# A change to a kernel

A Trainium2 kernel in raw Bass. Each change is traced through the code before it is run; then its result is given, and at the end why.

## The inputs

From the reference program:

~~~python
kernel_name = 'mk_conv_attn_hybrid_d4_conv_nhwc1024_r4_fd8e2f'
~~~

The reference program's inputs, by name, type and shape:

~~~text
x: float32 [8, 16, 16, 256]
L0_conv_w_qkv0: float32 [256, 768]
L0_conv_w_out0: float32 [256, 256]
L0_conv_w_qkv1: float32 [256, 768]
L0_conv_w_out1: float32 [256, 256]
L1_conv_qkv_w: float32 [256, 768]
L1_conv_qkv_b: float32 [768]
L1_conv_proj_w: float32 [256, 256]
L1_conv_proj_b: float32 [256]
L1_conv_rel_pos_h: float32 [111, 16]
L1_conv_rel_pos_w: float32 [55, 16]
L2_attn_wq: float32 [256, 256]
L2_attn_bq: float32 [256]
L2_attn_wk: float32 [256, 256]
L2_attn_bk: float32 [256]
L2_attn_wv: float32 [256, 256]
L2_attn_bv: float32 [256]
L2_attn_wo: float32 [256, 256]
L2_attn_bo: float32 [256]
L2_attn_gamma: float32 [256]
L2_attn_beta: float32 [256]
L2_ffn_Wg: float32 [8, 256]
L2_ffn_gate_bank: float32 [8, 256, 256]
L2_ffn_up_bank: float32 [8, 256, 256]
L2_ffn_down_bank: float32 [8, 256, 256]
L3_attn_w_attn: float32 [256, 768]
L3_attn_b_attn: float32 [768]
L3_attn_w_proj: float32 [256, 256]
L3_attn_b_proj: float32 [256]
L3_ffn_Wg: float32 [8, 256]
L3_ffn_routing_bias: float32 [8]
L3_ffn_W1: float32 [8, 682, 256]
L3_ffn_W2: float32 [8, 682, 256]
L3_ffn_W3: float32 [8, 256, 682]
L3_ffn_Ws1: float32 [682, 256]
L3_ffn_Ws2: float32 [682, 256]
L3_ffn_Ws3: float32 [256, 682]
~~~

## The kernel

This version passes the check below. Parts that the changes do not touch are left out, as marked.

~~~python
from contextlib import ExitStack
import concourse.bass as bass
import numpy as np
from concourse import mybir
F32, R32, BF16 = mybir.dt.float32, mybir.dt.float32r, mybir.dt.bfloat16
ALU = mybir.AluOpType
ACT = mybir.ActivationFunctionType
AX = mybir.AxisListType
P = 128
IMAGES, SIDE, D = 8, 16, 256
SEQ = SIDE * SIDE
TOKENS = IMAGES * SEQ
TILES = TOKENS // P
KD = D // P
HEADS, DH = 16, 16
BLOCK = 512
# ... lines 17 to 21 left out
ROW = D + 4
TOP, PACK4 = 4, 2 * P
PAIRS = [(0, 0), (1, 0), (2, 0), (0, 1), (1, 1), (0, 2)]
STACK = len(PAIRS) * DH
SHIFT = 2
RING = 3
class Phase:
    def __init__(self, nc, name):
        self.nc, self.name, self.ctx, self.sems = nc, name, ExitStack(), []
    def sem(self, name):
        s = self.ctx.enter_context(self.nc.semaphore(f"{self.name}_{name}"))
        self.sems.append(s)
        return s
    def sbuf(self, name, shape, dt=F32):
        return self.ctx.enter_context(self.nc.sbuf_tensor(f"{self.name}_{name}", shape, dt))
# ... lines 37 to 48 left out
        self.eng, self.sem, self.n = eng, sem, 0
# ... lines 50 to 56 left out
        last = eng.matmul(out, lhs(a, k), rhs(b, k), start=i == 0, stop=i == len(terms) - 1)
# ... lines 58 to 60 left out
        last = eng.matmul(out, lhs(k), rhs(k), start=k == 0, stop=k == n_k - 1)
# ... lines 62 to 68 left out
def normalise(nc, G, name, norm, loads=(), splits=(), rests=True, stats_there=False, eps=1e-5):
    X, U, RT, ident, ps = G["X"], G["U"], G["RT"], G["ident"], G["psum"]
# ... lines 71 to 85 left out
        src = X if gn else U
# ... lines 87 to 176 left out
class Stacks:
    def __init__(self, nc, G, name, kind):
        self.kind, self.phase = kind, Phase(nc, name)
        sb, sem = self.phase.sbuf, self.phase.sem
# ... lines 181 to 185 left out
    def load(self, eng, scr, b, j, i):
        part = PAIRS[i][j]
        src = scr[part, :, bass.ds(b * SEQ, SEQ)].rearrange("(h c) t -> c h t", c=DH)
        r = slice(i, i + len(PAIRS) * (DH - 1) + 1, len(PAIRS))
        dst = self.staged[r, j, :, :] if self.kind == "rows" else (self.q, self.k)[j][r, b % RING, :, :]
        eng.dma_start(dst, src).then_inc(self.stacked, 16)
    def load_v(self, eng, scr_v, b):
        for h in range(HEADS):
            src = scr_v[bass.ds(b * SEQ, SEQ), h * DH:(h + 1) * DH].rearrange("(g s) d -> s g d", s=DH)
            eng.dma_start(self.v_rows[(h % 8) * DH:(h % 8 + 1) * DH, b % 2, h // 8, :, :], src).then_inc(self.v_loaded, 16)
def project(nc, G, name, jobs, scr_v=None, stacks=None):
    RT, QF, KF, ps = G["RT"], G["QF"], G["KF"], G["psum"]
    with Phase(nc, name) as ph:
# ... lines 199 to 224 left out
        with nc.Block() as block:
            @block.sync
            def _(sp):
                for n in range(STEPS):
                    _, _, vt, scr_q, scr_k, block = part_of(n)
                    tokens = slice(block * BLOCK, (block + 1) * BLOCK)
# ... lines 231 to 252 left out
            def _(pe):
                for n in range(STEPS):
                    W = part_of(n)[0]["raw"]
# ... lines 256 to 274 left out
            def _(act):
                for n in range(STEPS):
                    W = part_of(n)[0]
# ... lines 278 to 290 left out
            def _(dve):
                def turn_block(n):
# ... lines 293 to 295 left out
                    for h in range(2):
                        b = 2 * block + h
                        src = RT[:, :, b * SEQ:(b + 1) * SEQ].rearrange("p k (y x) -> p k x y", x=SIDE)
# ... lines 299 to 329 left out
def attend(nc, G, name, kind, vt, scr_q, scr_k, wo, bo=None, stacks=None, scr_v=None, scr_r=None, by_columns=False, stats=False):
    X, U, ident, ps, masks = G["X"], G["U"], G["ident"], G["psum"], G["mask"]
    softmax, rel, rows = kind != "linear", kind == "rel", kind == "rows"
    K = STACK + SHIFT if softmax else STACK
    PR = 8
    UNITS = 16
# ... lines 336 to 339 left out
    with Phase(nc, name) as ph:
        QS = ph.sbuf("q_stack", [P, RING, HEADS, SEQ], BF16) if rows else stacks.q
# ... lines 342 to 358 left out
        S = {n: ph.sem(n) for n in names}
# ... lines 360 to 374 left out
        def load_stack(eng, b, which, with_rel, pairs=range(len(PAIRS))):
# ... lines 376 to 378 left out
            if with_rel:
                for i in range(6):
                    src = scr_r[i, :, bass.ds(b * SEQ, SEQ)].rearrange("(h c) t -> c h t", c=DH)
                    eng.dma_start(RL[spread(i), b % RING, :, :], src).then_inc(S["stacked"], 16)
        with nc.Block() as block:
            @block.sync
            def _(sp):
# ... lines 386 to 402 left out
                def place_max(b, half):
# ... lines 404 to 406 left out
                    for part in range(2):
                        row = QS[STACK + part:STACK + part + 1, b % RING, half * 8:half * 8 + 8, :]
# ... lines 409 to 577 left out
            def _(act):
                act.sem_inc(S["cr_ready"], 1)
                act.sem_inc(S["ct_ready"], 1)
                def copy_context(b, half):
# ... lines 582 to 585 left out
                    if rows:
                        src = bank.rearrange("p (g a s) -> p a g s", a=4, s=DH)
                        dst = CR[:, :, half * P:(half + 1) * P].rearrange("p a (g s) -> p a g s", s=DH)
                        act.activation(dst, src, ACT.Copy).then_inc(S["cr_ready"], 1)
                    elif by_columns:
                        for a in range(2):
                            src = bank[:, a * SEQ:(a + 1) * SEQ].rearrange("p (x y) -> p x y", y=SIDE)
# ... lines 593 to 623 left out
            def _(dve):
# ... lines 625 to 647 left out
                def mask(b, u):
# ... lines 649 to 651 left out
                def normalise_context(b, t):
                    dve.wait_ge(S["c_turned"], index(b, 2, t + 2))
                    src = ps[:, 5 + t, :].rearrange("p (h e) -> p h e", e=32)
# ... lines 655 to 662 left out
                def add_out(b):
# ... lines 664 to 667 left out
                    if stats:
                        dve.wait_ge(S["x_ready"], b + 2)
                        for t in range(2):
                            row = G["stats"][:, bass.ds(2 * b + t, 1), :].rearrange("p o n -> p (o n)")
                            src = (U if rows else X)[:, bass.ds(2 * b + t, 1), :].rearrange("p o n -> p (o n)")
# ... lines 673 to 716 left out
            def _(pool):
                def copy_v(b, quad):
# ... lines 719 to 724 left out
                    else:
                        src = vt[:, bass.ds(2 * b, 2), 4 * quad * DH:4 * (quad + 1) * DH]
# ... lines 727 to 748 left out
def attend_linear(nc, G, name, vt, scr_q, scr_k, wo, by_columns=False):
    X, ps, masks = G["X"], G["psum"], G["mask"]
    RING = 3
    PAIRS_OF = HEADS // 2
    HALF = HEADS // 2
    with Phase(nc, name) as ph:
        QS = ph.sbuf("q_stack", [P, RING, HEADS, SEQ], BF16)
# ... lines 756 to 763 left out
        S = {n: ph.sem(n) for n in names}
        per_stack = 16 * len(PAIRS)
        def load_stack(eng, b, j):
            for i, pair in enumerate(PAIRS):
                r = slice(i, i + len(PAIRS) * (DH - 1) + 1, len(PAIRS))
                src = (scr_q, scr_k)[j][pair[j], :, bass.ds(b * SEQ, SEQ)].rearrange("(h c) t -> c h t", c=DH)
# ... lines 770 to 774 left out
        with nc.Block() as block:
# ... lines 776 to 786 left out
            def _(pe):
                def scores(b, p):
# ... lines 789 to 794 left out
                    for u in range(2):
                        for t in range(2):
                            tokens = slice(t * P, (t + 1) * P)
# ... lines 798 to 864 left out
            def _(pool):
# ... lines 866 to 868 left out
                for b in range(IMAGES):
                    for half in range(2):
                        if b >= 2:
                            pool.wait_ge(S["pv_done"], 2 * (b - 2) + half + 1)
                        src = vt[:, 2 * b:2 * b + 2, half * P:(half + 1) * P].rearrange("p t (h s d) -> p t h s d", s=2, d=DH)
# ... lines 874 to 878 left out
def relative(nc, G, name, rel_h, rel_w, scr_r):
    QF, ps = G["QF"], G["psum"]
    with Phase(nc, name) as ph:
# ... lines 882 to 887 left out
        zeroed, done, ready = ph.sem("zeroed"), ph.sem("done"), ph.sem("ready")
        placed = [ph.sem(f"placed{axis}") for axis in range(2)]
        part1, rest1, part2, part3 = (ph.sem(s) for s in ("part1", "rest1", "part2", "part3"))
        spilled = [ph.sem(f"spilled{i}") for i in range(SLOTS)]
        UNITS = [(axis, t) for axis in range(2) for t in range(KD)]
        HALVES = 2 * len(UNITS)
# ... lines 894 to 903 left out
        with nc.Block() as block:
            @block.sync
            def _(sp):
                sp.wait_ge(zeroed, 2)
                for axis, table in enumerate((rel_h, rel_w)):
                    for j in range(8):
                        rows = slice(j * DH, (j + 1) * DH)
                        sp.dma_start(T[rows, axis, :, rows], table).then_inc(placed[axis], 16)
# ... lines 912 to 916 left out
                for s in spilled:
                    sp.wait_ge(s, 16 * HALVES // SLOTS)
            @block.tensor
            def _(pe):
                for u, (axis, t) in enumerate(UNITS):
                    pe.wait_ge(placed[axis], 16 * 8)
                    for g in range(4):
# ... lines 924 to 929 left out
                        last.then_inc(done, 1)
            @block.scalar
            def _(act):
                for u, (axis, t) in enumerate(UNITS):
                    if u >= 2:
                        act.wait_ge(rest1, 2 * (u - 1))
                    for g in range(4):
                        act.wait_ge(done, 4 * u + g + 1)
                        src = ps[:, 4 * (u % 2) + g, :].rearrange("p (q b o) -> p q b o", b=IMAGES, o=SIDE)
# ... lines 939 to 942 left out
            def _(dve):
# ... lines 944 to 957 left out
                finish(HALVES - 1)
            @block.gpsimd
            def _(pool):
                pool.memset(T[:, 1].rearrange("p q m -> p (q m)"), 0.0).then_inc(zeroed, 1)
                for c in range(HALVES):
# ... lines 963 to 966 left out
def route(nc, G, name, wg, bias, n_exp, top, first_col, softmax, scr_g=None, packs=None, pack=PACK, halves=True):
    RT, GW, ident, ps = G["RT"], G["GW"], G["ident"], G["psum"]
    with Phase(nc, name) as ph:
        WG = ph.sbuf("wg", [P, KD, n_exp])
        BG = ph.sbuf("bias", [P, n_exp])
        LT = ph.sbuf("logits_t", [n_exp, TOKENS])
# ... lines 973 to 976 left out
        MK = ph.sbuf("mask", [P, TILES, n_exp])
        MX = ph.sbuf("max", [P, TILES])
        EX = ph.sbuf("exp", [P, TILES, n_exp])
        loaded, done, ready, turned, chain, shifted, exped = (
            ph.sem(s) for s in ("loaded", "done", "ready", "turned", "chain", "shifted", "exped"))
        w_lo, x_hi, x_lo = (ph.sem(s) for s in ("w_lo", "x_hi", "x_lo"))
        gates_made, gates_turned, gates_ready, spilled = (
# ... lines 984 to 989 stand in the diff
            SO = ph.sbuf("slots", [P, TILES, n_exp])
            PK = ph.sbuf("picked", [P, TILES, n_exp])
            SF = ph.sbuf("slots_by_rank", [P, top, TILES])
# ... lines 993 to 995 left out
        GT = ph.sbuf("gates_t", [cols, TOKENS]) if scr_g is not None else None
        full = [P, TILES, n_exp, n_exp]
        with nc.Block() as block:
# ... lines 999 to 1008 left out
            def _(pe):
                pe.wait_ge(loaded, 16 * (1 + (bias is not None)))
                for n in range(BLOCKS):
# ... lines 1012 to 1014 left out
                    last.then_inc(done, 1)
                pe.wait_ge(ready, BLOCKS)
                for t in range(TILES):
                    last = pe.transpose(ps[:, 4, t * n_exp:(t + 1) * n_exp], LT[:, t * P:(t + 1) * P],
                                        ident[0:n_exp, 0:n_exp])
# ... lines 1020 to 1026 stand in the diff
                        pe.matmul(ps[:, 5, t * n_exp:n], G["ones"][:], mask[:, 0:n - t * n_exp], start=False, stop=t == TILES - 1)
                    pe.matmul(ps[:, 6, 0:n], G["ones"][:], mask, start=True, stop=True).then_inc(counted, 1)
                if scr_g is not None:
                    pe.wait_ge(gates_made, 1)
# ... lines 1031 to 1036 left out
            def _(act):
                for n in range(BLOCKS):
                    act.wait_ge(done, n + 1)
# ... lines 1040 to 1048 left out
            def _(dve):
# ... lines 1050 to 1057 left out
                if bias is not None:
                    link(dve.tensor_tensor(L[:], L[:], BG[:].unsqueeze(1).to_broadcast([P, TILES, n_exp]), ALU.add))
# ... lines 1060 to 1064 left out
                before = G["before"][:, 0:n_exp, 0:n_exp].unsqueeze(1).to_broadcast(full)
                link(dve.tensor_tensor(EQ[:], EQ[:], before, ALU.mult))
                link(dve.tensor_tensor(CMP[:], CMP[:], EQ[:], ALU.add))
# ... lines 1068 to 1073 stand in the diff
                    of_pack = G["count"][:, 0:packs].unsqueeze(2).to_broadcast([P, packs, n_exp])
                    link(dve.tensor_reduce(N8[:], ps[:, 6, 0:TILES * n_exp].rearrange("p (t e) -> p e t", e=n_exp), AX.X, ALU.add))
                    most = TOKENS // pack
                    link(dve.scalar_tensor_tensor(FULL[:], N8[:].unsqueeze(2).to_broadcast([P, n_exp, most]), 1.0 / pack,
                                                  G["count"][:, 0:most].unsqueeze(1).to_broadcast([P, n_exp, most]),
                                                  ALU.mult, ALU.is_gt))
                    link(dve.tensor_reduce(C8[:], FULL[:], AX.X, ALU.add))
                    link(dve.tensor_tensor(SQ[:], C8[:].unsqueeze(1).to_broadcast([P, n_exp, n_exp]),
                                           G["before"][:, 0:n_exp, 0:n_exp], ALU.mult))
                    link(dve.tensor_reduce(B8[:], SQ[:], AX.X, ALU.add))
                    link(dve.scalar_tensor_tensor(SO[:], B8[:].unsqueeze(1).to_broadcast(each), float(pack),
                                                  ps[:, 5, 0:TILES * n_exp].rearrange("p (t e) -> p t e", e=n_exp),
                                                  ALU.mult, ALU.add))
                    for k in range(top):
                        link(dve.scalar_tensor_tensor(PK[:], RK[:], float(k), SO[:], ALU.is_equal, ALU.mult))
                        link(dve.tensor_reduce(SF[:, k, :], PK[:], AX.X, ALU.add))
                    link(dve.tensor_copy(G["slots"][:], SF[:]))
                    link(dve.tensor_tensor(C8[:], C8[:], B8[:], ALU.add))
                    link(dve.tensor_tensor(PE[:], of_pack, C8[:].unsqueeze(1).to_broadcast([P, packs, n_exp]), ALU.is_ge))
                    link(dve.tensor_reduce(EF[:], PE[:], AX.X, ALU.add))
                    link(dve.tensor_scalar(EF[:], EF[:], float(n_exp - 1), float(first_col), ALU.min, ALU.add))
# ... lines 1095 to 1098 left out
                if not softmax:
                    link(dve.tensor_copy(dst, MK[:]))
                    return
                link(dve.tensor_reduce(MX[:], L[:], AX.X, ALU.max))
# ... lines 1103 to 1117 left out
def shared(nc, G, name, w, n_exp, n_h, n_rest, rest, scr_g, scr_x, packs):
    X, U, RT, GW, ps = G["X"], G["U"], G["RT"], G["GW"], G["psum"]
# ... lines 1120 to 1127 left out
    UX = G["x_rows"]
# ... lines 1129 to 1132 left out
    def tiles(e):
# ... lines 1134 to 1138 left out
    with Phase(nc, name) as ph:
# ... lines 1140 to 1144 left out
        S = {n: ph.sem(n) for n in names}
        numbered, scattered = ph.sem("numbered"), ph.sem("scattered")
        ids = ph.sbuf("ids", [P, TILES], mybir.dt.int32)
# ... lines 1148 to 1153 left out
        with nc.Block() as block:
            @block.sync
            def _(sp):
                sp.dma_start(WR[:], w[n_exp]).then_inc(S["loaded"], 16)
                per_tile = P // rest
                for e in range(n_exp):
                    m, j = divmod(e, per_tile)
                    end = P if j == per_tile - 1 or e == n_exp - 1 else (j + 1) * rest
                    row = scr_g[e:e + 1, :].rearrange("o n -> (o n)").partition_broadcast(end - j * rest)
                    sp.dma_start(gates_of(m)[j * rest:end], row).then_inc(S["gates_loaded"], 16)
                sp.wait_ge(scattered, 16 * TOP * TILES)
            @block.tensor
            def _(pe):
# ... lines 1167 to 1173 left out
                def use_hidden(e, r, n, m):
                    s = slot(e, n, m)
                    pe.wait_ge(S["g_lo"], tile(e, n, m) + 1)
                    for t in range(TT):
                        if m == 0:
                            pe.wait_ge(S["added"], (e * BLOCKS + n) * TT + t + 1)
# ... lines 1180 to 1182 left out
                        last.then_inc(S["used"], 1)
# ... lines 1184 to 1202 left out
            def _(act):
                def steps(e, r, n, splits):
                    for m in range(tiles(e)):
# ... lines 1206 to 1209 left out
                        if m == LAG - 1 and splits:
                            if not (isinstance(e, int) and e == 0):
                                act.wait_ge(S["used"], e * (BLOCKS * n_h * TT))
# ... lines 1213 to 1221 left out
            def _(dve):
                dve.sem_inc(S["hidden"], 2)
                dve.sem_inc(S["added"], TT)
                def add_out(e, n):
                    column = 0 if n_rest and is_last(e) else e
                    for t in range(TT):
                        dve.wait_ge(S["used"], (tile(e, n, tiles(e) - 1)) * TT + t + 1)
                        x, gate = X[:, n * TT + t, :], GW[:, n * TT + t, bass.ds(column, 1)]
                        dve.scalar_tensor_tensor(x, ps[:, 4 + t, 0:D], gate, x, ALU.mult, ALU.add).then_inc(S["added"], 1)
                def steps(e, n, before):
                    first = before is None
                    for m in range(tiles(e)):
                        c, s = tile(e, n, m), slot(e, n, m)
                        dve.wait_ge(S["silu"], c + 1)
                        if not first or m >= 2:
                            dve.wait_ge(S["g_lo"], c - 1)
# ... lines 1238 to 1245 left out
                        if not first or m >= 2:
                            dve.wait_ge(S["used"], (c - 1) * TT)
# ... lines 1248 to 1254 left out
                        steps(e, n, (e, n - 1))
                expert(0, 0)
                expert(1, 1)
# ... lines 1258 to 1264 stand in the diff
                pool.tensor_copy(UX[:, :, D + 1], G["gate_of_rank"][:, 0, :]).then_inc(numbered, 1)
                pool.wait_ge(numbered, 4)
                pool.wait_ge(G["emptied"], 16)
                def scatter(i):
# ... lines 1269 to 1277 stand in the diff
                def steps(e, r, n, splits):
                    for m in range(tiles(e)):
                        s = slot(e, n, m)
                        pool.wait_ge(S["g_hi"], tile(e, n, m) + 1)
                        pool.tensor_tensor(GS[:, 1, s], GF[:, s], GS[:, 0, s], ALU.subtract).then_inc(S["g_lo"], 1)
                        if m == LAG - 1 and splits:
                            pool.wait_ge(S["w_hi"], e * PARTS + n + 1)
                            q = slice(n * PART, (n + 1) * PART)
                            pool.tensor_tensor(WS[:, 1 - r, 1, q], WR[:, q], WS[:, 1 - r, 0, q],
                                               ALU.subtract).then_inc(S["w_split"], 1)
                        scatter(2 * tile(e, n, m))
                        scatter(2 * tile(e, n, m) + 1)
# ... lines 1290 to 1294 left out
def streamed(nc, G, name, w, n_h, packs, scr_x, scr_y, out):
    X, ident, ps = G["X"], G["ident"], G["psum"]
    UP = 2 * KD * P
# ... lines 1298 to 1304 stand in the diff
        SU = ph.sbuf("up_split", [P, 2, 2, WU], R32)
        SD = ph.sbuf("down_split", [P, 2, 2, WD], R32)
        XT = ph.sbuf("x_pack", [P, RINGX, HALVES, ROW])
        XS = ph.sbuf("x_split", [P, 2, 2, KD, PACK4], R32)
        SL = ph.sbuf("silu", [P, 2, PACK4])
        hidden = ps[:, 3, 0:PACK4]
        GS = ph.sbuf("hidden_split", [P, 2, 2, PACK4], R32)
# ... lines 1312 to 1324 stand in the diff
            return SU[:, r, a, o:o + P]
        def down(r, a, m):
            return SD[:, r, a, m * D:(m + 1) * D]
# ... lines 1328 to 1333 left out
        with nc.Block() as block:
            @block.sync
            def _(sp):
                def load_weights(i):
                    r = i % 2
                    e = sp.value_load(G["pack_expert"][0:1, i:i + 1], min_val=0, max_val=w.shape[0] - 1)
                    row = w[bass.ds(e, 1)].rearrange("o p n -> (o p) n")
                    if i >= 2:
                        sp.wait_ge(S["up_lo"], (i - 1) * n_h)
                    sp.dma_start(RU[:, r], row[:, 0:WU]).then_inc(up_loaded[r], 16)
                    if i >= 2:
                        sp.wait_ge(S["down_lo"], (i - 1) * n_h)
                    sp.dma_start(RD[:, r], row[:, WU:WU + WD]).then_inc(down_loaded[r], 16)
                def load_x(i):
                    if i >= RINGX:
                        sp.wait_ge(S["x_turned"], i - RINGX + 1)
                        sp.wait_ge(S["id_ready"], 2 * HALVES * (i - RINGX + 1))
                    src = scr_x[i * PACK4:(i + 1) * PACK4, :].rearrange("(j p) d -> p j d", p=P)
                    sp.dma_start(XT[:, i % RINGX], src).then_inc(x_loaded[i % RINGX], 16)
                load_x(0)
                load_weights(0)
# ... lines 1355 to 1382 stand in the diff
                    pe.wait_ge(x_loaded[i % RINGX], 16 * (i // RINGX + 1))
                    if i:
                        pe.wait_ge(S["x_lo"], i)
                    for j in range(HALVES):
# ... lines 1387 to 1401 left out
                def use_hidden(i, m):
                    c = i * n_h + m
                    pe.wait_ge(S["g_lo"], c + 1)
                    pe.wait_ge(S["down_lo"], c + 1)
                    if m == 0 and i >= 2:
                        pe.wait_ge(S["y_ready"], i - 1)
                    for t in range(HALVES):
# ... lines 1409 to 1411 left out
                    last.then_inc(S["used"], 1)
# ... lines 1413 to 1424 left out
            def _(act):
# ... lines 1426 to 1437 left out
                def high_down(i, m):
# ... lines 1439 to 1441 left out
                    if i >= 2:
                        act.wait_ge(S["used"], (i - 2) * n_h + m + 1)
# ... lines 1444 to 1447 left out
                for i in range(packs):
                    for m in range(n_h):
# ... lines 1450 to 1458 left out
                        if c >= 2:
                            act.wait_ge(S["used"], c - 1)
# ... lines 1461 to 1464 left out
            def _(dve):
# ... lines 1466 to 1468 left out
                def low_down(i, m):
                    r, q = i % 2, slice(m * D, (m + 1) * D)
                    dve.wait_ge(S["down_hi"], i * n_h + m + 1)
                    dve.tensor_tensor(SD[:, r, 1, q], RD[:, r, q], SD[:, r, 0, q], ALU.subtract).then_inc(S["down_lo"], 1)
# ... lines 1473 to 1479 stand in the diff
                    last.then_inc(S["y_ready"], 1)
                low_x(0)
                for i in range(packs):
                    for m in range(n_h):
                        c = i * n_h + m
                        dve.wait_ge(S["silu"], c + 1)
                        if c:
                            dve.wait_ge(S["g_lo"], c)
# ... lines 1488 to 1490 left out
                            low_x(i + 1)
                        dve.wait_ge(S["g_hi"], c + 1)
                        dve.tensor_tensor(GS[:, 1, c % 2], hidden, GS[:, 0, c % 2], ALU.subtract).then_inc(S["g_lo"], 1)
# ... lines 1494 to 1506 stand in the diff
                    r = i % 2
                    pool.wait_ge(S["up_hi"], i * n_h + m + 1)
                    pool.tensor_tensor(tile_of(SU[:, r, 1], m), tile_of(RU[:, r], m), tile_of(SU[:, r, 0], m), ALU.subtract).then_inc(S["up_lo"], 1)
                def take_ids(i):
                    pool.wait_ge(x_loaded[i % RINGX], 16 * (i // RINGX + 1))
                    for j in range(HALVES):
                        pool.tensor_copy(ID[:, i, j], XT[:, i % RINGX, j, D:D + 1]).then_inc(S["id_ready"], 1)
                        pool.tensor_copy(GT[:, i, j], XT[:, i % RINGX, j, D + 1:D + 2]).then_inc(S["id_ready"], 1)
# ... lines 1515 to 1523 stand in the diff
                take_ids(1)
                for i in range(packs):
# ... lines 1526 to 1535 stand in the diff
    X, U, UX, W, ident, ps = G["X"], G["U"], G["x_rows"], G["w_all"], G["ident"], G["psum"]
    n_h = hidden // P
    UP = 2 * KD * hidden
    TURN, TAKE = 1, 2
    with Phase(nc, name) as ph:
        RINGX, AHEAD = 8, 5
        XT = ph.sbuf("x_pack", [P, RINGX, ROW])
# ... lines 1543 to 1546 left out
        Y = ph.sbuf("y_pack", [P, 3, D])
        ID = ph.sbuf("token_of_slot", [P, packs, 1], mybir.dt.uint32)
        scattered = [ph.sem(f"scattered{i}") for i in range(TILES)]
        x_loaded, y_stored = [ph.sem(f"x_loaded{r}") for r in range(RINGX)], [ph.sem(f"y_stored{r}") for r in range(3)]
        back = [ph.sem(f"back{i}") for i in range(4)]
        names = ["x_turned", "x_ready", "up_done", "silu", "hidden", "h_turned", "h_ready", "down_done", "y_ready", "id_ready",
                 "added", "stats"]
        S = {n: ph.sem(n) for n in names}
# ... lines 1555 to 1562 left out
        with nc.Block() as block:
            @block.sync
            def _(sp):
                def load_x(i):
                    if i >= RINGX:
                        sp.wait_ge(S["x_turned"], i - RINGX + 1)
                        sp.wait_ge(S["id_ready"], i - RINGX + 1)
                    sp.dma_start(XT[:, i % RINGX], scr_x[i * PACK:(i + 1) * PACK, :]).then_inc(x_loaded[i % RINGX], 16)
                for done in scattered:
                    sp.wait_ge(done, 16)
                for i in range(packs):
                    load_x(i)
                for r in range(3):
                    sp.wait_ge(y_stored[r], 16 * ((packs + 2 - r) // 3))
                for c in range(4):
                    tokens = slice(c * BLOCK, (c + 1) * BLOCK)
                    sp.dma_start(U[:, 4 * c:4 * c + 4, :], scr_y[tokens, :].rearrange("(t p) d -> p t d", p=P)).then_inc(back[c], 16)
            @block.tensor
            def _(pe):
# ... lines 1582 to 1605 left out
                def use_hidden(i):
                    pe.wait_ge(S["h_ready"], i + 1)
                    if i >= 2:
                        pe.wait_ge(S["y_ready"], i - 1)
# ... lines 1610 to 1645 left out
            def _(dve):
                for i in range(packs + TAKE):
# ... lines 1648 to 1652 left out
                    if i >= TAKE:
                        j = i - TAKE
                        dve.wait_ge(S["down_done"], j + 1)
                        if j >= 3:
                            dve.wait_ge(y_stored[j % 3], 16 * (j // 3))
                        dve.tensor_copy(Y[:, j % 3], out_bank(j)).then_inc(S["y_ready"], 1)
                for t in range(TILES):
                    dve.wait_ge(back[t // 4], 16)
                    dve.tensor_tensor(X[:, t, :], X[:, t, :], U[:, t, :], ALU.add).then_inc(S["added"], 1)
                    if stats:
                        dve.wait_ge(S["added"], t + 1)
                        dve.bn_stats(G["stats"][:, t, :], X[:, t, :]).then_inc(S["stats"], 1)
            @block.gpsimd
            def _(pool):
                pool.wait_ge(G["emptied"], 16)
                for t in range(TILES):
                    slot = bass.IndirectOffsetOnAxis(ap=G["slots"][:, 0, t:t + 1], axis=0)
                    pool.indirect_dma_start(scr_x, slot, UX[:, t, :], None, bounds_check=packs * PACK - 1,
                                            oob_is_err=False).then_inc(scattered[t], 16)
                def take_ids(i):
                    pool.wait_ge(x_loaded[i % RINGX], 16 * (i // RINGX + 1))
                    pool.tensor_copy(ID[:, i], XT[:, i % RINGX, D:D + 1]).then_inc(S["id_ready"], 1)
                for i in range(AHEAD):
                    take_ids(i)
                for i in range(packs):
                    if i + AHEAD < packs:
                        take_ids(i + AHEAD)
                    pool.wait_ge(S["id_ready"], i + 1)
                    pool.wait_ge(S["y_ready"], i + 1)
                    token = bass.IndirectOffsetOnAxis(ap=ID[:, i, :], axis=0)
                    pool.indirect_dma_start(scr_y, token, Y[:, i % 3, :], None, bounds_check=TOKENS - 1,
                                            oob_is_err=False).then_inc(y_stored[i % 3], 16)
def program(nc, A, out):
    scr = {n: nc.dram_tensor(f"scr_{n}", [3, D, TOKENS], BF16, kind="Internal").ap() for n in ("q0", "k0", "q1", "k1")}
    scr["r"] = nc.dram_tensor("scr_r", [6, D, TOKENS], BF16, kind="Internal").ap()
    scr["g"] = nc.dram_tensor("scr_g", [9, TOKENS], F32, kind="Internal").ap()
    packs2 = TOKENS // PACK + ROUTED - 1
# ... lines 1690 to 1696 stand in the diff
        def sb(name, shape, dt=F32):
            return ctx.enter_context(nc.sbuf_tensor(name, shape, dt))
# ... lines 1699 to 1711 stand in the diff
                def _(sp):
                    sp.dma_start(X[:], A["x"].rearrange("b (t y) x c -> (y x) (b t) c", t=2)).then_inc(loaded, 16)
                    sp.dma_start(G["ident"][:], A["c_ident"]).then_inc(loaded, 16)
                    sp.dma_start(G["group_avg"][:], A["c_group"]).then_inc(loaded, 16)
                    sp.dma_start(G["mask"][:], A["c_mask"]).then_inc(loaded, 16)
                    for i in range(len(PAIRS)):
                        sp.dma_start(where32[i:i + len(PAIRS) * (DH - 1) + 1:len(PAIRS), :],
                                     A["c_where"][i * DH:(i + 1) * DH, :]).then_inc(loaded, 16)
                    sp.dma_start(G["before"][:], A["c_before"]).then_inc(loaded, 16)
                @block.gpsimd
# ... lines 1722 to 1733 stand in the diff
                    dve.tensor_copy(G["where"][:], where32[:]).then_inc(cast, 1)
        fill = ctx.enter_context(Phase(nc, "fill"))
        filled = fill.sem("filled")
# ... lines 1737 to 1740 left out
        def attention_inputs(queries=None):
# ... lines 1742 to 1744 left out
            for n in ("RT", "KF") if queries is not None else ("RT", "QF", "KF"):
                G[n] = part.enter_context(nc.sbuf_tensor(f"{n}_{nc.next_id()}", [P, KD, TOKENS], F32))
            return part
        def projection(part, name, wqkv, bias=None):
            def sb(n, shape, dt=F32):
                return part.enter_context(nc.sbuf_tensor(f"{name}_{n}", shape, dt))
            raw, W, loads, col = sb("w_raw", [P, KD, 3 * D]), {}, [], 0
# ... lines 1752 to 1755 left out
            if bias:
                W["bias_qk"], W["bias_v"] = sb("bias_qk", [P, 4]), sb("bias_v", [P, 2, D])
# ... lines 1758 to 1787 left out
        with ExitStack() as part:
            G["GW"] = part.enter_context(nc.sbuf_tensor("gates4", [P, TILES, ROUTED], F32))
            G["slots"] = part.enter_context(nc.sbuf_tensor("slots4", [P, 1, TILES], mybir.dt.uint32))
            G["pack_expert"] = part.enter_context(nc.sbuf_tensor("pack_expert4", [P, packs2], mybir.dt.int32))
            UX = G["x_rows"] = part.enter_context(nc.sbuf_tensor("x_rows4", [P, TILES, ROW], F32))
            W = G["w_all"] = part.enter_context(nc.sbuf_tensor("w_all4", [P, ROUTED, A["w_ffn2"].shape[2]], F32))
            outer = part.enter_context(Phase(nc, "w4"))
            G["w_loaded"], G["emptied"] = outer.sem("w_loaded"), outer.sem("emptied")
            empty = scr["x2"].rearrange("(a p) d -> p a d", p=P)
            ahead = [(empty, G["empty"][:].unsqueeze(1).to_broadcast([P, packs2, ROW]), G["emptied"])]
# ... lines 1798 to 1801 left out
            with nc.sbuf_tensor("x_norm4", [P, KD, TOKENS], F32) as RT:
                G["RT"] = RT
                rows = dict(G, U=UX[:, :, 0:D])
# ... lines 1805 to 1817 left out
        with ExitStack() as part:
            def sb(name, shape, dt=F32):
                return part.enter_context(nc.sbuf_tensor(name, shape, dt))
# ... lines 1821 to 1823 left out
            G["GW"] = sb("gates6", [P, TILES, cols])
            G["slots"] = sb("slots6", [P, TOP, TILES], mybir.dt.uint32)
            G["gate_of_rank"] = sb("gate_of_rank6", [P, TOP, TILES])
            G["pack_expert"] = sb("pack_expert6", [P, packs4], mybir.dt.int32)
            UX = G["x_rows"] = sb("x_rows6", [P, TILES, ROW])
            G["emptied"] = filled
            with ExitStack() as inner:
                for n, shape, dt in (("RT", [P, KD, TOKENS], F32), ("x_split", [P, 2, KD, TOKENS], R32),
                                     ("w_raw", [P, w.shape[2]], F32), ("w_split", [P, 2, 2, w.shape[2]], R32)):
                    G[n] = inner.enter_context(nc.sbuf_tensor(f"{n}6", shape, dt))
                normalise(nc, dict(G, U=UX[:, :, 0:D]), "n6", "layer", [(G["w_raw"][:], w[0])],
                          [(G["w_raw"], G["w_split"][:, 0])], rests=False)
                route(nc, G, "g6", A["L3_ffn_Wg"], A["L3_ffn_routing_bias"], ROUTED, TOP, 1, True, scr["g"], packs4, PACK4)
                shared(nc, G, "h6", w, cols, n_h, n_rest, rest, scr["g"], scr["x4"], packs4)
            streamed(nc, G, "e6", w, n_h, packs4, scr["x4"], scr["y4"], out)
def affine_norm(nc, G, name, gamma, beta, ahead, rows, eps=1e-5):
    X, U = G["X"], G["U"]
    with Phase(nc, name) as ph:
        GB = ph.sbuf("gamma_beta", [P, 2, D])
        ids = ph.sbuf("ids", [P, TILES], mybir.dt.int32)
        numbered = ph.sem("numbered")
# ... lines 1845 to 1848 left out
            ph.sem(s) for s in ("loaded", "chain", "var_ready", "std_ready", "scaled", "with_beta"))
        with nc.Block() as block:
            @block.sync
# ... lines 1852 to 1861 stand in the diff
            def _(dve):
                link = Chain(dve, chain)
                for t in range(TILES):
# ... lines 1865 to 1877 left out
                for t in range(TILES):
                    dve.wait_ge(scaled, t + 1)
                    dve.wait_ge(with_beta, t + 1)
                    dve.scalar_tensor_tensor(X[:, t, :], U[:, t, :], RS[:, t:t + 1], X[:, t, :], ALU.mult,
                                             ALU.add).then_inc(chain, 1)
            @block.gpsimd
            def _(pool):
                pool.iota(ids[:], [[P, TILES]], base=0, channel_multiplier=1).then_inc(numbered, 1)
                pool.memset(rows[:, :, D + 1:ROW], 0.0).then_inc(numbered, 1)
                pool.wait_ge(numbered, 2)
                pool.tensor_copy(rows[:, :, D], ids[:]).then_inc(numbered, 1)
                pool.wait_ge(loaded, 32)
                for t in range(TILES):
                    pool.tensor_tensor(X[:, t, :], X[:, t, :], GB[:, 1, :], ALU.add).then_inc(with_beta, 1)
# ... lines 1892 to 1900 left out
    same = (i[:, None] // SIDE == i[None, :] // SIDE).astype(np.float32) / SIDE
# ... lines 1902 to 1916 left out
    n_h, rest = divmod(hidden, P)
# ... lines 1918 to 1940 left out
~~~

## The check

Each version is built for the chip and then run in the instruction-level simulator with its race detector on. The run must end, and the outputs must be finite and agree with the reference within bounds. A version can fail by a data race, a semaphore race, a deadlock, NaN or inf, wrong values, a read of memory that it has not written, or a refusal by the build. The simulator fills memory that was never written with NaN and refuses most reads of bytes that still belong to an earlier tile.

## Change 1, to the kernel above

~~~diff
--- before.py
+++ after.py
@@ -984,6 +984,7 @@
             ph.sem(s) for s in ("gates_made", "gates_turned", "gates_ready", "spilled"))
         masked, counted = ph.sem("masked"), ph.sem("counted")
         if packs:
+            MB = ph.sbuf("mask_units", [P, TILES, n_exp], BF16)
             N8, C8, B8 = (ph.sbuf(n, [P, n_exp]) for n in ("tokens_of", "packs_of", "first_pack"))
             SQ = ph.sbuf("pairs", [P, n_exp, n_exp])
             FULL = ph.sbuf("packs_held", [P, n_exp, TOKENS // pack])
@@ -1020,7 +1021,7 @@
                 last.then_inc(turned, 1)
                 if packs:
                     pe.wait_ge(masked, 1)
-                    mask = MK[:].rearrange("p t e -> p (t e)")
+                    mask = MB[:].rearrange("p t e -> p (t e)")
                     n = TILES * n_exp
                     pe.matmul(ps[:, 5, 0:n], G["lower"][:], mask, start=True, stop=False)
                     for t in range(1, TILES):
@@ -1068,6 +1069,7 @@
                 link(dve.tensor_reduce(RK[:], CMP[:], AX.X, ALU.add))
                 link(dve.tensor_scalar(MK[:], RK[:], float(top) - 0.5, None, ALU.is_lt))
                 if packs:
+                    link(dve.tensor_copy(MB[:], MK[:]))
                     dve.sem_inc(masked, 1)
                     dve.wait_ge(counted, 1)
                     each = [P, TILES, n_exp]
@@ -1258,7 +1260,7 @@
                 add_out(last_expert, BLOCKS - 1)
             @block.gpsimd
             def _(pool):
-                pool.iota(ids[:], [[TOP * P, TILES]], base=0, channel_multiplier=TOP).then_inc(numbered, 1)
+                pool.iota(ids[:], [[P, TILES]], base=0, channel_multiplier=1).then_inc(numbered, 1)
                 pool.memset(UX[:, :, D + 1:ROW], 0.0).then_inc(numbered, 1)
                 pool.wait_ge(numbered, 2)
                 pool.tensor_copy(UX[:, :, D], ids[:]).then_inc(numbered, 1)
@@ -1269,9 +1271,8 @@
                     k, t = divmod(i, TILES)
                     if k and t == 0:
                         pool.wait_ge(scattered, 16 * i)
-                        pool.tensor_scalar(UX[:, :, D], UX[:, :, D], 1.0, None, ALU.add).then_inc(numbered, 1)
                         pool.tensor_copy(UX[:, :, D + 1], G["gate_of_rank"][:, k, :]).then_inc(numbered, 1)
-                        pool.wait_ge(numbered, 4 + 2 * k)
+                        pool.wait_ge(numbered, 4 + k)
                     slot = bass.IndirectOffsetOnAxis(ap=G["slots"][:, k, t:t + 1], axis=0)
                     pool.indirect_dma_start(scr_x, slot, UX[:, t, :], None, bounds_check=packs * PACK4 - 1,
                                             oob_is_err=False).then_inc(scattered, 16)
@@ -1298,7 +1299,6 @@
     WU, WD = n_h * UP, n_h * D
     LAG, RINGX = 2, 4
     HALVES = PACK4 // P
-    CHUNK = 2
     with Phase(nc, name) as ph:
         RU = ph.sbuf("up_raw", [P, 2, WU])
         RD = ph.sbuf("down_raw", [P, 2, WD])
@@ -1312,13 +1312,10 @@
         Y = ph.sbuf("y_pack", [P, 2, HALVES, D])
         GT = ph.sbuf("gate_of_slot", [P, packs, HALVES, 1])
         ID = ph.sbuf("row_of_slot", [P, packs, HALVES, 1], mybir.dt.uint32)
-        YB = ph.sbuf("y_back", [P, 4, CHUNK, TOP, D])
         up_loaded, down_loaded = ([ph.sem(f"{n}{r}") for r in range(2)] for n in ("up_loaded", "down_loaded"))
-        y_stored = [ph.sem(f"y_stored{r}") for r in range(2)]
         x_loaded = [ph.sem(f"x_loaded{r}") for r in range(RINGX)]
-        back = [ph.sem(f"back{r}") for r in range(4)]
         names = ["x_turned", "x_hi", "x_lo", "up_hi", "up_lo", "down_hi", "down_lo", "up_done", "silu", "hidden", "g_hi",
-                 "g_lo", "used", "y_ready", "id_ready", "added", "stored"]
+                 "g_lo", "used", "y_ready", "id_ready", "placed", "y_stored", "stored"]
         S = {n: ph.sem(n) for n in names}
         def up(r, a, k, m, which):
             o = which * (WU // 2) + k * n_h * P + m * P
@@ -1355,28 +1352,16 @@
                 load_x(1)
                 load_weights(1)
                 load_x(2)
+                sp.dma_start(scr_y[0:TOKENS, :].rearrange("(t p) d -> p t d", p=P), X[:]).then_inc(S["placed"], 16)
+                sp.dma_start(scr_y[TOKENS:TOKENS + P, :], G["empty"][:, 0:D]).then_inc(S["placed"], 16)
                 for i in range(2, packs):
                     if i + 1 < packs:
                         load_x(i + 1)
                     load_weights(i)
-                for r in range(2):
-                    sp.wait_ge(y_stored[r], 16 * HALVES * ((packs + 1 - r) // 2))
-                tokens = scr_y.rearrange("(t p k) d -> p t k d", p=P, k=TOP)
-                rows = out.rearrange("b (t y) x c -> (y x) (b t) c", t=2)
-                for c in range(TILES // CHUNK):
-                    tiles = slice(c * CHUNK, (c + 1) * CHUNK)
-                    if c >= 4:
-                        sp.wait_ge(S["added"], (c - 3) * TOP)
-                    sp.dma_start(YB[:, c % 4], tokens[:, tiles]).then_inc(back[c % 4], 16)
-                    if c >= 3:
-                        done = slice((c - 3) * CHUNK, (c - 2) * CHUNK)
-                        sp.wait_ge(S["added"], (c - 2) * TOP)
-                        sp.dma_start(rows[:, done], X[:, done, :]).then_inc(S["stored"], 16)
-                for c in range(TILES // CHUNK - 3, TILES // CHUNK):
-                    done = slice(c * CHUNK, (c + 1) * CHUNK)
-                    sp.wait_ge(S["added"], (c + 1) * TOP)
-                    sp.dma_start(rows[:, done], X[:, done, :]).then_inc(S["stored"], 16)
-                sp.wait_ge(S["stored"], 16 * (TILES // CHUNK))
+                sp.wait_ge(S["y_stored"], 16 * HALVES * packs)
+                sp.dma_start(out.rearrange("b (q y) x c -> (b q) (y x c)", q=P // IMAGES),
+                             scr_y[0:TOKENS, :].rearrange("(p r) d -> p (r d)", p=P)).then_inc(S["stored"], 16)
+                sp.wait_ge(S["stored"], 16)
             @block.tensor
             def _(pe):
                 def turn_x(i):
@@ -1473,7 +1458,7 @@
                 def take_out(i):
                     dve.wait_ge(S["used"], (i + 1) * n_h)
                     if i >= 2:
-                        dve.wait_ge(y_stored[i % 2], 16 * HALVES * (i // 2))
+                        dve.wait_ge(S["y_stored"], 16 * HALVES * (i - 1))
                     dve.wait_ge(S["id_ready"], 2 * HALVES * (i + 1))
                     for t in range(HALVES):
                         last = dve.tensor_scalar(Y[:, i % 2, t], out_bank(i, t), GT[:, i, t], None, ALU.mult)
@@ -1494,13 +1479,6 @@
                         if m == LAG and i:
                             take_out(i - 1)
                 take_out(packs - 1)
-                for c in range(TILES // CHUNK):
-                    dve.wait_ge(back[c % 4], 16 * (c // 4 + 1))
-                    tokens = X[:, c * CHUNK:(c + 1) * CHUNK, :]
-                    for k in range(TOP):
-                        if k:
-                            dve.wait_ge(S["added"], c * TOP + k)
-                        dve.tensor_tensor(tokens, YB[:, c % 4, :, k, :], tokens, ALU.add).then_inc(S["added"], 1)
             @block.gpsimd
             def _(pool):
                 def low_up(i, m):
@@ -1515,9 +1493,13 @@
                 def scatter(i, j):
                     pool.wait_ge(S["id_ready"], 2 * (i * HALVES + j) + 1)
                     pool.wait_ge(S["y_ready"], i + 1)
+                    if i == 0 and j == 0:
+                        pool.wait_ge(S["placed"], 32)
+                    else:
+                        pool.wait_ge(S["y_stored"], 16 * (i * HALVES + j))
                     row = bass.IndirectOffsetOnAxis(ap=ID[:, i, j, :], axis=0)
-                    pool.indirect_dma_start(scr_y, row, Y[:, i % 2, j, :], None, bounds_check=TOP * TOKENS - 1,
-                                            oob_is_err=False).then_inc(y_stored[i % 2], 16)
+                    pool.indirect_dma_start(scr_y, row, Y[:, i % 2, j, :], None,
+                                            compute_op=ALU.add).then_inc(S["y_stored"], 16)
                 for m in range(n_h):
                     low_up(0, m)
                 take_ids(0)
@@ -1526,10 +1508,13 @@
                     for m in range(n_h):
                         if i + 1 < packs:
                             low_up(i + 1, m)
-                        if i and m >= n_h - HALVES:
-                            scatter(i - 1, m - n_h + HALVES)
+                        if i >= 2 and m == 1:
+                            scatter(i - 2, 1)
+                        if i and m == n_h - 1:
+                            scatter(i - 1, 0)
                         if m == 1 and i + 2 < packs:
                             take_ids(i + 2)
+                scatter(packs - 2, 1)
                 for j in range(HALVES):
                     scatter(packs - 1, j)
 def routed(nc, G, name, hidden, packs, scr_x, scr_y, stats=False):
@@ -1690,7 +1675,7 @@
     scr["x2"] = nc.dram_tensor("scr_x2", [packs2 * PACK, ROW], F32, kind="Internal").ap()
     packs4 = TOP * TOKENS // PACK4 + ROUTED - 1
     scr["x4"] = nc.dram_tensor("scr_x4", [packs4 * PACK4, ROW], F32, kind="Internal").ap()
-    scr["y4"] = nc.dram_tensor("scr_y4", [TOP * TOKENS, D], F32, kind="Internal").ap()
+    scr["y4"] = nc.dram_tensor("scr_y4", [TOKENS + P, D], F32, kind="Internal").ap()
     scr["y2"] = nc.dram_tensor("scr_y2", [TOKENS, D], F32, kind="Internal").ap()
     scr["v"] = nc.dram_tensor("scr_v", [TOKENS, D], F32, kind="Internal").ap()
     with ExitStack() as ctx:
@@ -1699,13 +1684,14 @@
         G = {"X": sb("x_tokens", [P, TILES, D]), "U": sb("u_tokens", [P, TILES, D]), "ident": sb("ident", [P, P]),
              "group_avg": sb("group_avg", [P, P]), "mask": sb("mask", [P, 2, P]),
              "stats": sb("stats", [P, TILES, 6]), "where": sb("where", [STACK, SEQ], BF16), "before": sb("before", [P, 8, 8]),
-             "lower": sb("lower", [P, P]), "ones": sb("ones", [P, P]), "count": sb("count", [P, packs4]), "empty": sb("empty_row", [P, ROW])}
+             "lower": sb("lower", [P, P], BF16), "ones": sb("ones", [P, P], BF16), "count": sb("count", [P, packs4]), "empty": sb("empty_row", [P, ROW])}
         G["psum"] = ctx.enter_context(nc.psum_tensor("psum", [P, 8, 512], F32))
         X = G["X"]
         with Phase(nc, "load") as ph:
             where32 = ph.sbuf("where32", [STACK, SEQ])
             steps = ph.sbuf("steps", [P, P], mybir.dt.int32)
             counts = ph.sbuf("counts", [P, packs4], mybir.dt.int32)
+            spare = ph.sbuf("spare", [P, 1], mybir.dt.int32)
             loaded, cast, counted = ph.sem("loaded"), ph.sem("cast"), ph.sem("counted")
             with nc.Block() as block:
                 @block.sync
@@ -1722,12 +1708,14 @@
                 def _(pool):
                     pool.iota(steps[:], [[1, P]], base=0, channel_multiplier=-1).then_inc(counted, 1)
                     pool.iota(counts[:], [[1, packs4]], base=0, channel_multiplier=0).then_inc(counted, 1)
+                    pool.iota(spare[:], [[1, 1]], base=TOKENS, channel_multiplier=1).then_inc(counted, 1)
                 @block.vector
                 def _(dve):
                     dve.memset(G["ones"][:], 1.0).then_inc(cast, 1)
                     dve.memset(G["empty"][:, 0:D], 0.0).then_inc(cast, 1)
-                    dve.memset(G["empty"][:, D:ROW], 2.0 * TOP * TOKENS).then_inc(cast, 1)
-                    dve.wait_ge(counted, 2)
+                    dve.memset(G["empty"][:, D + 1:ROW], 0.0).then_inc(cast, 1)
+                    dve.wait_ge(counted, 3)
+                    dve.tensor_copy(G["empty"][:, D:D + 1], spare[:]).then_inc(cast, 1)
                     dve.tensor_scalar(G["lower"][:], steps[:], 0.5, None, ALU.is_gt).then_inc(cast, 1)
                     dve.tensor_copy(G["count"][:], counts[:]).then_inc(cast, 1)
                     dve.wait_ge(loaded, 16 * (5 + len(PAIRS)))
@@ -1852,10 +1840,10 @@
             def _(sp):
                 for i, v in enumerate((gamma, beta)):
                     sp.dma_start(GB[:, i, :], v.partition_broadcast(P)).then_inc(loaded, 16)
-                for dst, src, landed in ahead:
-                    sp.dma_start(dst, src).then_inc(landed, 16)
             @block.scalar
             def _(act):
+                for dst, src, landed in ahead:
+                    act.dma_start(dst, src).then_inc(landed, 16)
                 act.wait_ge(var_ready, 1)
                 act.activation(SD[:], VE[:], ACT.Sqrt).then_inc(std_ready, 1)
             @block.vector
~~~

### Trace

1. Hunks in order.
 - `route`: new `MB` (BF16, [P, TILES, n_exp]) is copied from `MK` before `masked`, and the PE reads it for banks 5 and 6.
 - `shared`: ids become plain token numbers, the +1 per rank is gone, and the `numbered` wait becomes `4 + k`.
 - `streamed`: `YB`, `back` and `added` go. `placed` and a single `y_stored` come in. X and a zero block are copied to `scr_y`. The scatters accumulate, one at a time, and one DMA writes `out`.
 - `program`: `scr_y4` becomes [TOKENS + P, D], `lower` and `ones` become BF16, and column D of `empty` becomes TOKENS + p.
 - `affine_norm`: the `ahead` DMAs move from SP to ACT.

2. `route`: is `MB` complete when the PE reads it? `link(dve.tensor_copy(MB[:], MK[:]))` stands before `dve.sem_inc(masked, 1)`. The old code put `sem_inc` right after a `link`, but a bare increment is no completion signal, so this depends on `link` waiting. The body of `Chain` is left out. Dependent pairs such as `RK`, then `MK`, go through `link` with no other wait, and the Trainium skill's Vector page says a same-engine read after write needs a semaphore, so a passing `link` has to supply it. Whether it waits after its instruction or before the next one is not printed. Its argument is already built when it runs, so a wait placed there follows the instruction.

3. Operands: `G["lower"]`, `G["ones"]` and `mask` are all BF16, so both matmul operands match and the output is fp32 PSUM. Values are 0 and 1, and sums reach at most 2048 in fp32, so they are exact. Bank 5 still opens once with `start=True` and bank 6 has its own group. The slice `mask[:, 0:n - t * n_exp]` is unchanged in shape. `lower` is produced by `is_gt`, giving 0 or 1. Any other use of `ones` would be in left-out lines; none is printed.

4. Space: `MB` takes 16 * 8 * 2 = 256 bytes per partition, while `lower` and `ones` give back 512. In `streamed`, `YB` gave back 4 * 2 * 4 * 256 * 4 = 32 KiB. No growth to sum.

5. `shared` numbering: iota, memset and two copies give `numbered` = 4. At k = 1 one copy gives 5 and the wait is 5; at k = 3 the value and wait are 7. Before the copy, `pool.wait_ge(scattered, 16 * i)` waits for all earlier scatters (i = 16 at k = 1), so no DMA still reads column D + 1. Column D is constant at t * 128 + p.

6. Load block: `counted` gets three increments and the wait is 3, so `spare` is written before its copy. Columns 0:D, D and D+1:ROW of `empty` are disjoint and together complete. `cast` gains no net visible consumer: the removed memset and the two replacements make one more increment, and no printed line waits for a total. The line that fills x4 is left out; x2 is filled with "(a p) d -> p a d", giving slot a * 128 + p the id 2048 + p.

7. The `empty` row also serves `routed`. Its filler was 16384 and was skipped by `bounds_check=TOKENS - 1`. Now it is 2048 + p, whose least value 2048 exceeds 2047, so it is still skipped with `oob_is_err=False`.

8. Duplicates inside one accumulating scatter? The DMA page says repeated rows in one DMA lose addends. One scatter covers 128 slots of a single expert's pack, and a token picks an expert at most once, so real rows differ. Filler rows: `XT` is loaded "(j p) d -> p j d", so with x4 filled like x2, partition p holds 2048 + p, distinct per partition. Real ids are at most 2047, below all fillers. Largest row 2175 fits the 2176-row tensor, so dropping `bounds_check` causes no overrun. Filler gates are 0 and filler x is 0, so finite zeros are added to rows that the second placed DMA initialised.

9. Duplicates across scatters: the same page demands a wait on the earlier accumulate. The issue order, by hand:
 - i = 1: (0,0) at m = n_h - 1.
 - i = 2: (0,1) at m = 1, then (1,0).
 - i = packs - 1: (packs-3,1), then (packs-2,0).
 - Tail: (packs-2,1), (packs-1,0), (packs-1,1).

 Each waits for `16 * (i * HALVES + j)`: 16 for (0,1), 32 for (1,0). That is the exact number of predecessors, all fully landed. Only one is in flight on `y_stored`, so no partial increments can fill another's count.

10. Initial data: (0,0) waits for `placed` at 32, the full sum of two DMAs, so intermediate increments cannot satisfy it. X was finished in `shared`, and no printed line in `streamed` writes it.

11. Reuse of `Y`: take_out(i) waits for 32 * (i - 1). For i = 2 that is 32, both scatters of pack 0. For i = 3 it is 64. Slot i % 2 last held pack i - 2, so this covers its reads.

12. Is there a cycle? Pool in trip i, m = 1, needs `y_ready` >= i - 1, made by take_out(i - 2) in DVE trip i - 1. That needs the split weights of pack i - 1, finished by Pool in trip i - 2, and `y_stored` 32 * (i - 3), ending with (i-4,1), issued in Pool trip i - 2. At m = n_h - 1 Pool needs take_out(i - 1) in DVE trip i, m = 2. That needs pack i's `up_lo`, finished in Pool trip i - 1, and scatter (i-3,1), also in trip i - 1. take_ids(i + 2) now follows the scatter at m = 1. Its load is issued before load_weights(i + 1), and nothing in take_out(i - 2) needs those ids: it asks for `id_ready` 4 * (i - 1). take_out(packs - 1) needs (packs-3,1), issued inside the loop. No cycle. The ACT and PE orders are partly left out but unchanged.

13. Final copy: SP waits for 16 * HALVES * packs, every scatter. Input layout puts token (2b + t) * 128 + y * 16 + x at image b, row 8t + y, column x, which is natural order. `out` with q = 16 has one image row per partition, and `scr_y` "(p r) d" has r = 16 tokens: p = b * 16 + q, r = x. Both are [128, 4096]. SP then waits for `stored` 16.

14. `affine_norm`: the x2 fill and the other `ahead` DMAs now start on ACT, an HWDGE queue like SP. They carry the same semaphores, and the first x2 scatter still waits for `emptied` 16. `act` issues them before its own wait and they block on nothing.

15. Weighing: no fault emerges. What stays unseen is the x4 fill line, `link`, and other users of `ones`. The riskiest new access is the accumulate into `scr_y`, closed by `pool.wait_ge(S["y_stored"], 16 * (i * HALVES + j))` and the per-partition filler rows. The forecast is a pass.

Verdict before the run: it passes the check (chance of passing: 83 in 100).

### Result

The version passed the check.

## Why change 1 passed

A near version failed with a data race:

~~~text
RaceCondition: Single-core race (core 0)
READ(scr_y4) without proper synchronization with prior op WRITE(scr_y4) that updates e6_y_stored1 to 80, but this READ only waited on e6_y_stored1 >= 64 since its last clear or decrement (64 increments before that are not counted). Both are SDMA packets (numbered per (queue, engine) ring, over the whole run, in the order their producers registered them): prior is packet #113 on SWDGE queue 0 (qPoolDynamic) engine 8; current is packet #114 on SWDGE queue 0 (qPoolDynamic) engine 8: same ring (engine 8), but no packet from #113 up to (not including) #114 carries DMB, and a bit on the later packet [cut]
[cut]
~~~

From that version to this one (the hunks that bear on the fault; 3 others are left out):

~~~diff
--- before.py
+++ after.py
@@ -1314,8 +1314,7 @@
         ID = ph.sbuf("row_of_slot", [P, packs, HALVES, 1], mybir.dt.uint32)
         up_loaded, down_loaded = ([ph.sem(f"{n}{r}") for r in range(2)] for n in ("up_loaded", "down_loaded"))
-        y_stored = [ph.sem(f"y_stored{r}") for r in range(2)]
         x_loaded = [ph.sem(f"x_loaded{r}") for r in range(RINGX)]
         names = ["x_turned", "x_hi", "x_lo", "up_hi", "up_lo", "down_hi", "down_lo", "up_done", "silu", "hidden", "g_hi",
-                 "g_lo", "used", "y_ready", "id_ready", "placed", "stored"]
+                 "g_lo", "used", "y_ready", "id_ready", "placed", "y_stored", "stored"]
         S = {n: ph.sem(n) for n in names}
         def up(r, a, k, m, which):
@@ -1498,9 +1496,9 @@
                     if i == 0 and j == 0:
                         pool.wait_ge(S["placed"], 32)
-                    if i and j == 0:
-                        pool.wait_ge(y_stored[(i - 1) % 2], 16 * HALVES * ((i + 1) // 2))
+                    else:
+                        pool.wait_ge(S["y_stored"], 16 * (i * HALVES + j))
                     row = bass.IndirectOffsetOnAxis(ap=ID[:, i, j, :], axis=0)
                     pool.indirect_dma_start(scr_y, row, Y[:, i % 2, j, :], None,
-                                            compute_op=ALU.add).then_inc(y_stored[i % 2], 16)
+                                            compute_op=ALU.add).then_inc(S["y_stored"], 16)
                 for m in range(n_h):
                     low_up(0, m)
~~~

The weak point is the accumulating scatter into `scr_y`. Two packs of different experts can name the same token row, and, if x4 is filled as x2 is, both halves of one pack can name the same filler row `TOKENS + p`. The DMA page states the deciding rule: an accumulate reads its destination and writes it later, so the next one must wait for the earlier DMA's full semaphore.

In the near version only `if i and j == 0:` waited, on `y_stored[(i - 1) % 2]`. `scatter(i, 1)` never waited for `scatter(i, 0)`. The message fits pack 5. Packs 1 and 3 bring `e6_y_stored1` to 64, and `scatter(4, 0)` waits for `16 * 2 * (5 // 2)` = 64. `scatter(5, 0)` then raises it to 80 and `scatter(5, 1)` reads. Pack 5 is inferred from these counts, since the message gives only the semaphore values. The message also says that sharing a ring gave no order, and the DMA page agrees.

Here `pool.wait_ge(S["y_stored"], 16 * (i * HALVES + j))` asks for every earlier scatter: 16 * 11 = 176 before (5, 1). With one scatter in flight on one semaphore, no partial increments can fill another's count. The first scatter waits for `placed` at 32. Before the change, scatters were plain copies into `TOP * TOKENS` rows, one row per token and rank, so they did not overlap.

The trace in hindsight. The forecast was right. Step 9 decided it: each wait equals 16 times the number of predecessors, 16 for (0,1) and 32 for (1,0), which is the order the near version lacked. Step 8 covers repeats inside one DMA, where no wait could help, and steps 11 and 12 recount correctly. Step 2 rested on the left-out body of `Chain`, step 6 on unseen waits on `cast`, step 8 on the left-out x4 fill, and step 12 partly on left-out ACT and PE lines. The pass settles these doubts for the simulator only; nothing here was run on a chip.

To carry over. When plain scatters to separate rows become accumulating scatters to shared rows, check that each waits for the full completion count of every earlier one, including the other half of its own pack, and that no index repeats within one DMA.
